# A change to a kernel

A Trainium2 kernel in raw Bass. Each change is traced through the code before it is run; then its result is given, and at the end why.

## The inputs

From the reference program:

~~~python
kernel_name = 'mk_decoder_preln_d4_seqx_r8_226d7c'
~~~

The reference program's inputs, by name, type and shape:

~~~text
x: float32 [8, 128, 256]
ctx_2048: float32 [8, 128, 256]
fside_S2_0: float32 [128]
L0_attn_w_qkv: float32 [384, 256]
L0_attn_w_proj: float32 [256, 256]
L0_attn_q_gain: float32 [16]
L0_ffn_Wr: float32 [32, 256]
L0_ffn_U: float32 [32, 256, 16]
L0_ffn_V: float32 [32, 16, 256]
L0_ffn_attr: float32 [32, 32]
L0_ffn_Wa: float32 [1, 32]
L1_attn_Wq: float32 [256, 256]
L1_attn_Wk: float32 [256, 256]
L1_attn_Wv: float32 [256, 256]
L1_attn_Wo: float32 [256, 256]
L1_attn_bank_weights: float32 [16, 4]
L1_attn_memories: float32 [4, 16, 16, 16]
L1_attn_memory_norms: float32 [4, 16, 16]
L1_xattn_Wq: float32 [256, 256]
L1_xattn_bq: float32 [256]
L1_xattn_Wkv: float32 [256, 512]
L1_xattn_bkv: float32 [512]
L1_xattn_Wp: float32 [256, 256]
L1_xattn_bp: float32 [256]
L1_ffn_gate_W_packed: int32 [2048, 128]
L1_ffn_gate_scales: float32 [2048, 8]
L1_ffn_up_W_packed: int32 [2048, 128]
L1_ffn_up_scales: float32 [2048, 8]
L1_ffn_down_W_packed: int32 [256, 1024]
L1_ffn_down_scales: float32 [256, 64]
L2_attn_w_qkv: float32 [768, 256]
L2_attn_w_out: float32 [256, 256]
L2_attn_b_out: float32 [256]
L2_xattn_k: float32 [16, 256]
L2_ffn_gate_w: float32 [704, 256]
L2_ffn_up_w: float32 [704, 256]
L2_ffn_down_w: float32 [256, 704]
L2_ffn_gate_s: float32 [704]
L2_ffn_up_s: float32 [704]
L2_ffn_down_s: float32 [256]
L3_attn_Wqkv: float32 [768, 256]
L3_attn_WO: float32 [256, 256]
L3_xattn_wq: float32 [256, 256]
L3_xattn_bq: float32 [256]
L3_xattn_wkv: float32 [512, 256]
L3_xattn_bkv: float32 [512]
L3_xattn_wp: float32 [256, 256]
L3_xattn_bp: float32 [256]
L3_ffn_w_ln1: float32 [256]
L3_ffn_wq: float32 [256, 256]
L3_ffn_bq: float32 [256]
L3_ffn_wk: float32 [256, 256]
L3_ffn_bk: float32 [256]
L3_ffn_wv: float32 [256, 256]
L3_ffn_bv: float32 [256]
L3_ffn_wo: float32 [256, 256]
L3_ffn_w_ln2: float32 [256]
L3_ffn_w_router: float32 [256, 8]
L3_ffn_w_gate_e: float32 [8, 256, 176]
L3_ffn_w_up_e: float32 [8, 256, 176]
L3_ffn_w_down_e: float32 [8, 176, 256]
L3_ffn_w_sh_gate: float32 [256, 704]
L3_ffn_w_sh_up: float32 [256, 704]
L3_ffn_w_sh_down: float32 [704, 256]
L3_ffn_w_sh_eg: float32 [256, 1]
~~~

## The kernel

This version passes the check below. Parts that the changes do not touch are left out, as marked.

~~~python
import math
from contextlib import ExitStack
import numpy as np
import concourse.bass as bass
from concourse import mybir
F32 = mybir.dt.float32
BF16 = mybir.dt.bfloat16
I32 = mybir.dt.int32
I16 = mybir.dt.int16
ALU = mybir.AluOpType
ACT = mybir.ActivationFunctionType
AX = mybir.AxisListType
P = 128
NB = 8
E = 256
H = 16
HD = 16
G = 4
TG = G * P
EC = E // P
PARTS = 6
PR = PARTS * HD
# ... lines 23 to 25 left out
BITS = 3
# ... lines 27 to 46 left out
CONSTB = [("identb", P), ("mqk", P), ("mkq", P), ("selh", H * P), ("onesb", P), ("sele", 12 * P)]
def width(pack):
    return sum(w for _, w in pack)
def kernel(**inputs):
# ... lines 51 to 88 left out
        bank=row(a["L1_attn_bank_weights"].reshape(EC, 8, 4).transpose(0, 2, 1)))
# ... lines 90 to 103 left out
    def columns(w):
        return np.concatenate([w, np.zeros(768 - 704, f)]).reshape(6, P).T
    packs["l2f"] = dict(gs=columns(a["L2_ffn_gate_s"]), us=columns(a["L2_ffn_up_s"]), ds=row(a["L2_ffn_down_s"]))
# ... lines 107 to 119 left out
    head = np.arange(H * BITS) // BITS
    cb = dict(identb=np.eye(P), mqk=np.where(p[None] > p[:, None], MASKED, 0),
              mkq=np.where(p[:, None] > p[None], MASKED, 0),
              selh=tall(np.repeat((head[:, None] == np.arange(H)[None]), P, 1).astype(f)), onesb=np.ones((P, P)),
              sele=tall((np.arange(9 * BITS)[:, None] % 9 == expert[None]).astype(f)))
# ... lines 125 to 151 left out
    out = nc.dram_tensor("out", (NB, P, E), F32, kind="ExternalOutput").ap()
# ... lines 153 to 156 left out
def decoder(nc, ap, out):
    with ExitStack() as ctx:
        def sb(name, shape, dt=F32):
            return ctx.enter_context(nc.sbuf_tensor(name, shape, dt))
        const = sb("const", [P, width(PACKS["const"])])
        constb = sb("constb", [P, width(CONSTB)], BF16)
        keep = sb("keep", [P, width(PACKS["keep"])])
        half_at = [0, max(width(PACKS[n]) for n in HALF if HALF[n] == 0)]
        arena = sb("arena", [P, half_at[1] + max(width(PACKS[n]) for n in HALF if HALF[n] == 1)])
        w3 = sb("w3", [P, 2, EC, E])
        aw_row = sb("aw_row", [P, 32])
        bank_w = sb("bank_w", [P, EC, 4, 8])
        v_scale = sb("v_scale", [P, 4])
        log255 = sb("log255", [P, 1])
        half_neg = sb("half_neg", [P, G * 32])
        KTX = sb("KTX", [P, H, NB * P], BF16)
        VX = sb("VX", [P, NB, H, 32], BF16)
        acts = sb("acts", [P, 6, G, E])
        X, XN, HN, CTX = (acts[:, i] for i in range(4))
        XT, CXT = (acts[:, 4 + i].rearrange("p g e -> p (g e)").rearrange("p (c t) -> p c t", c=EC) for i in range(2))
        O = sb("O", [P, G, E])
        scratch = sb("scratch", [P, 3, 2048])
        F, F2, PT = (scratch[:, i] for i in range(3))
        Fh = F.rearrange("p (g h d) -> p g h d", g=G, d=HD)
        F2h = F2.rearrange("p (g h d) -> p g h d", g=G, d=HD)
        V = sb("V", [P, G, H, 32])
        QS = sb("QS", [P, 2, H, PARTS, HD], BF16)
        KS = sb("KS", [P, 2, H, PARTS, HD], BF16)
        QTX = sb("QTX", [P, H, TG], BF16)
        QT, KT = (QTX[:].rearrange("p h t -> p (h t)")[:, i * 2 * H * P:(i + 1) * 2 * H * P]
                  .rearrange("p (a h t) -> p a h t", a=2, h=H) for i in range(2))
        OT = sb("OT", [P, 512])
# ... lines 189 to 198 stand in the diff
        sums = sb("sums", [P, G, H])
        small = sb("small", [P, 16, G * 32])
        mask2 = sb("mask2", [P, G, 32])
        combs = sb("combs", [P, G, BITS, 9], BF16)
        stat = sb("stat", [P, G, 6])
        mv = sb("mv", [P, G, 2])
        rstd = sb("rstd", [P, G])
        PS = ctx.enter_context(nc.psum_tensor("PS", [P, 8, 512], F32))
        f1 = nc.dram_tensor("f1_weights", (F1_CHUNKS, P, CH), F32, kind="Internal").ap()
        def psb(b, n=1):
            return PS[:, b:b + n].rearrange("p b f -> p (b f)").bitcast(BF16)
# ... lines 210 to 218 left out
        def partb(name):
            at = 0
            for n, w in CONSTB:
                if n == name:
                    break
                at += w
            return constb[:, at:at + w]
# ... lines 226 to 230 left out
        ident, identb = part("const", "ident"), partb("identb")
# ... lines 232 to 234 left out
        def S(name):
            if name not in sems:
                sems[name] = ctx.enter_context(nc.semaphore(name))
            return sems[name]
        def step(eng, ins, name):
            counts[name] = counts.get(name, 0) + 1
            ins.then_inc(S(name), 1)
            eng.wait_ge(S(name), counts[name])
        def signal(ins, name):
            counts[name] = counts.get(name, 0) + 1
            ins.then_inc(S(name), 1)
# ... lines 246 to 249 left out
        def split_steps(e, D, src, hi, mid, lo, r):
            n = len(hi.shape) - len(src.shape)
            def over(x, slots):
                return spread(x, 2, slots.shape[2]) if n else x
            first = (lambda s: s[:, :, 0]) if n else (lambda s: s)
            D(e.tensor_copy(hi, over(src, hi)))
            D(e.tensor_tensor(r, src, first(hi), ALU.subtract))
            D(e.tensor_copy(mid, over(r, mid)))
            D(e.tensor_tensor(r, r, first(mid), ALU.subtract))
            return e.tensor_copy(lo, r)
        def split_q(e, D, src, i):
# ... lines 261 to 263 left out
            return split_steps(e, D, src, t[:, :, 0:3], t[:, :, 3:5], t[:, :, 5], r)
        def split_k(e, D, src, i, rest=1):
# ... lines 266 to 268 left out
            D(split_steps(e, D, src, t[:, :, 0], t[:, :, 1], t[:, :, 2], r))
            D(e.tensor_copy(t[:, :, 3:5], t[:, :, 0:2]))
            return e.tensor_copy(t[:, :, 5], t[:, :, 0])
        def quantise(e, D, x, s, rs, amax, levels=127.0):
            D(e.tensor_reduce(amax, x, AX.X, ALU.max, apply_absolute_value=True))
            D(e.tensor_scalar(s, amax, 1.0 / levels, 1e-8, ALU.mult, ALU.max))
            D(e.reciprocal(rs, s))
            over = len(x.shape) - 1
            D(e.tensor_tensor(x, x, spread(rs, over, x.shape[-1]), ALU.mult))
# ... lines 278 to 281 left out
        qtx_flat = QTX[:].rearrange("p h t -> p (h t)").bitcast(F32)
# ... lines 283 to 289 left out
        dve_mem = dict(codes=[words(tail, 0), words(tail, 1)], scales=[words(tail, 2), words(acts_flat, 0)],
                       outs=[words(F, 0, 2), words(F2, 0, 2)], mag=words(qtx_flat, 2), sign=words(qtx_flat, 3),
                       val=words(qtx_flat, 4), over=words(PT, 0))
# ... lines 293 to 298 left out
        def decode(e, D, N, mem, i):
            c16 = mem["over"].bitcast(I16)[:, 0:W]
            mag, sign = mem["mag"].bitcast(I16), mem["sign"].bitcast(I16)
            val, over, factor = (mem[n].bitcast(BF16) for n in ("val", "over", "sign"))
            if e is nc.gpsimd:
# ... lines 304 to 312 left out
                N(e.tensor_scalar(factor, factor, 0.125, 0.5, ALU.mult, ALU.add))
            else:
                D(e.tensor_copy(c16, mem["codes"][i % 2].bitcast(I32)))
                for nib in range(2):
                    N(e.tensor_scalar(words(mag, nib), c16, 4 * nib, 7, ALU.logical_shift_right, ALU.bitwise_and))
                    (D if nib else N)(e.tensor_scalar(words(sign, nib), c16, 4 * nib + 3, 1, ALU.logical_shift_right,
                                                      ALU.bitwise_and))
                N(e.tensor_scalar(factor, sign, -1.0, 0.5, ALU.mult, ALU.add))
            N(e.tensor_scalar(over, mag, 4.0, 0.0, ALU.subtract, ALU.max))
# ... lines 322 to 326 left out
            for nib in range(2):
                v = words(val, nib)
                for m in range(2):
                    o = mem["outs"][i % 2].rearrange("p (r w) -> p r w", r=2)[:, :, m * E + nib * P:m * E + nib * P + P]
                    N(e.tensor_tensor(o, v[:, m * E:(m + 1) * E].rearrange("p (r n) -> p r n", r=2),
                                      sc[:, m * E:(m + 1) * E].rearrange("p (r n) -> p r n", r=2), ALU.mult))
                o = mem["outs"][i % 2][:, nib * W + 2 * E:nib * W + 3 * E]
                ins = e.tensor_tensor(o, v[:, 2 * E:3 * E], sc[:, 2 * E:3 * E], ALU.mult)
                if nib == 0:
                    N(ins)
            return ins
        def pool_pieces(pool, n):
            def Q(ins, name="g_pool"):
# ... lines 340 to 359 left out
        with nc.Block() as block:
# ... lines 361 to 378 left out
            def _(pe):
# ... lines 380 to 420 left out
                for b in range(NB):
# ... lines 422 to 426 left out
                    for h in range(H):
                        mm = pe.transpose(psb(4 * (b % 2), 2)[0:PR, h * P:(h + 1) * P],
                                          KS[:, b % 2, h].rearrange("p s d -> p (s d)"), identb)
                    mm.then_inc(S("p_kt"), 1)
                pe.wait_ge(S("p_vi"), 1)
                for b in range(NB):
                    if b >= 2:
                        pe.wait_ge(S("p_vx"), b - 1)
                    for c in range(4):
                        mm = pe.transpose(psb(2 + b % 2)[:, c * P:(c + 1) * P], VTI[:, c, b * P:(b + 1) * P], identb)
                    mm.then_inc(S("p_vt"), 1)
            @block.scalar
            def _(act):
                def A(ins, name="p_act"):
                    step(act, ins, name)
# ... lines 442 to 444 left out
                for i in range(4):
                    A(act.copy(CAT[:, i // 2, (i % 2) * 512:(i % 2 + 1) * 512], PS[:, 4 + i, :]), "p_ctxT")
                for t in range(8):
                    act.wait_ge(S("p_v"), t + 1)
                    A(act.activation(VT[:, t // 2, (t % 2) * 512:(t % 2 + 1) * 512], PS[:, t % 4, :], ACT.Identity,
                                     bias=pro["bv"][:, t // 2:t // 2 + 1]), "p_vT")
                act.wait_ge(S("p_small"), 1)
                A(act.activation(small[:, 0, 0:32], PS[:, 6, 0:32], ACT.Exp, scale=-1.0), "p_exp")
                act.wait_ge(S("p_bank"), 1)
                A(act.activation(small[:, 1, 0:64], small[:, 1, 0:64], ACT.Exp), "p_exp")
                for b in range(NB):
                    act.wait_ge(S("p_kt"), b + 1)
                    A(act.copy(KTX[0:PR, :, b * P:(b + 1) * P],
                               psb(4 * (b % 2), 2)[0:PR, :].rearrange("p (h t) -> p h t", h=H)), "p_kT")
                for b in range(NB):
                    act.wait_ge(S("p_vt"), b + 1)
                    A(act.copy(VX[:, b].rearrange("p h d -> p (h d)"), psb(2 + b % 2)[:, 0:512]), "p_vx")
# ... lines 462 to 473 left out
            def _(dve):
                def D(ins, name="p_dve"):
                    step(dve, ins, name)
                D(dve.memset(log255[:], math.log(255.0)))
# ... lines 478 to 498 left out
                am, s, rs = small[:, 2, 0:4], small[:, 3, 0:4], small[:, 4, 0:4]
                D(quantise(dve, D, w3n, s, rs, am))
                D(dve.tensor_tensor(w3n, w3n, spread(s, 2, E), ALU.mult), "p_w3q")
                dve.wait_ge(S("p_k"), 1)
                D(dve.tensor_tensor(KA.rearrange("p b h d -> p b (h d)"),
                                    PS[:, 4:8].rearrange("p b (a e) -> p (b a) e", a=2),
                                    spread(pro["bk"], 1, NB), ALU.add), "p_kev")
                am, s, rs = small[:, 5], small[:, 6], small[:, 7]
                KAf = KA.rearrange("p b h d -> p (b h) d")
                D(quantise(dve, D, KAf, s, rs, am))
# ... lines 509 to 515 left out
                D(dve.tensor_reduce(small[:, 8, 0:H].rearrange("p (c h) -> p c h", c=EC), bk, AX.X, ALU.max))
# ... lines 517 to 520 left out
                D(dve.tensor_reduce(small[:, 8, 0:H].rearrange("p (c h) -> p c h", c=EC), bs, AX.X, ALU.add))
# ... lines 522 to 529 left out
                for b in range(NB):
# ... lines 531 to 534 left out
                D(dve.tensor_reduce(small[:, 2, 0:4], VT, AX.X, ALU.max, apply_absolute_value=True))
                D(dve.tensor_scalar(small[:, 3, 0:4], small[:, 2, 0:4], 1.0 / 127.0, 1e-8, ALU.mult, ALU.max))
                D(dve.reciprocal(small[:, 4, 0:4], small[:, 3, 0:4]))
                D(dve.tensor_copy(v_scale[:], small[:, 3, 0:4]))
# ... lines 539 to 543 left out
                def N(ins, name="p_dve"):
                    signal(ins, name)
                for i in range(DVE_PIECES):
                    dve.wait_ge(S(f"f_ld{i % 2}"), 32 * (i // 2 + 1))
                    if i >= 2:
                        dve.wait_ge(S(f"f_st{i % 2}"), 32 * (i // 2))
                    D(decode(dve, D, N, dve_mem, i), "f_out")
# ... lines 551 to 557 stand in the diff
                 "l3a", "l3o", "l3x", "l3p", "h1", "h1o", "h2"]
        T = {n: i for i, n in enumerate(TURNS)}
        BY_NORM = {"l2o": 2, "l3o": 3, "h1o": 5}
        TIN = {n: i for i, n in enumerate(t for t in TURNS if t != "ctx" and t not in BY_NORM)}
        LINEAR = ["l0q", "l0p", "l0h", "l0v", "l1q", "l1m", "l1p", "xq", "xp", "l2q", "l2p", "l3q", "l3p", "yq", "ykv", "yp",
                  "hq", "hp", "hr"]
        L = {n: G * i for i, n in enumerate(LINEAR)}
# ... lines 565 to 573 left out
        def w3d(pk, n, c=EC):
            return packw[pk, n].rearrange("p (c n) -> p c n", c=c)
        toep = QTX[:].rearrange("p h t -> p (h t)").bitcast(F32).rearrange("p (h l) -> p h l", h=H)
        QSf = QS[:].rearrange("p a h s d -> p a h (s d)")
        KSf = KS[:].rearrange("p a h s d -> p a h (s d)")
        selh = partb("selh").rearrange("p (h t) -> p h t", h=H)
# ... lines 580 to 587 stand in the diff
        def by_sequence(tile):
            return tile.rearrange("p c (g t) -> p (c g) t", g=G)
        def conv_of(h):
# ... lines 591 to 601 stand in the diff
                @block.sync
                def _(sp):
                    xv, cv = (ap[n].rearrange("b t e -> t b e") for n in ("x", "ctx"))
                    sp.dma_start(X, xv[:, bass.ds(it * G, G), :]).then_inc(S("ld_x"), 16)
                    sp.dma_start(CTX, cv[:, bass.ds(it * G, G), :]).then_inc(S("ld_c"), 16)
                    def pack(n):
# ... lines 608 to 643 left out
                    sp.dma_start(ov[:, bass.ds(it * G, G), :], X).then_inc(S("st_x"), 16)
                    sp.wait_ge(S("st_x"), 16)
                @block.tensor
                def _(pe):
# ... lines 648 to 685 left out
                    def attention(k):
                        nk, group = KV[k], H // KV[k]
                        def turn_queries(g):
                            n = k * G + g
                            pe.wait_ge(S("a_qs"), n + 1)
                            for s in range(2):
                                if n:
                                    pe.wait_ge(S(f"a_kT{s}"), n)
                                for h in range(8):
                                    mm = pe.transpose(psb(s)[0:PR, h * P:(h + 1) * P], QSf[:, g % 2, 8 * s + h], identb)
                                mm.then_inc(S("a_qt"), 1)
                        def turn_keys(g, s):
# ... lines 698 to 703 left out
                            for h in range(nk // 2):
                                mm = pe.transpose(psb(s)[0:PR, h * P:(h + 1) * P], KSf[:, g % 2, nk // 2 * s + h],
                                                  identb)
                            mm.then_inc(S("a_kt"), 1)
                        def scores_of(c, name, product):
                            if CAUSAL[k]:
                                pe.matmul(PS[:, 4 + c], identb, spread(partb(name), 1, 4), start=True, stop=False,
                                          skip_group_check=True)
                            for j in range(4):
                                a, b = product(4 * c + j)
                                mm = pe.matmul(PS[:, 4 + c, j * P:(j + 1) * P], a, b, start=j == 0 and not CAUSAL[k],
                                               stop=True, skip_group_check=True)
                            return mm
                        def scores(g, chunks):
# ... lines 718 to 721 left out
                            for c in chunks:
                                if n:
                                    pe.wait_ge(S("a_exp"), 4 * (n - 1) + c + 1)
                                scores_of(c, "mqk", lambda h: (QT[0:PR, g % 2, h], KT[0:PR, g % 2, h // group]))\
                                    .then_inc(S("a_s"), 1)
                        def maxima(g):
# ... lines 728 to 731 left out
                            pe.transpose(psb(3)[0:H * BITS, 0:P], NMS[:].rearrange("p h b -> p (h b)"), identb)\
                              .then_inc(S("a_mt"), 1)
                        def scores_turned(g):
                            for c in range(4):
                                pe.wait_ge(S("a_read"), 4 * (k * G + g) + c + 1)
                                scores_of(c, "mkq", lambda h: (KT[0:PR, g % 2, h // group], QT[0:PR, g % 2, h]))
                        def less_maxima(g):
                            pe.wait_ge(S("a_mT"), k * G + g + 1)
                            for c in range(4):
                                for j in range(4):
                                    mm = pe.matmul(PS[:, 4 + c, j * P:(j + 1) * P], selh[:, 4 * c + j], NMT[:],
                                                   start=False, stop=True, skip_group_check=True)
                                mm.then_inc(S("a_st"), 1)
                        def values(g, c):
                            pe.wait_ge(S("a_exp"), 4 * (k * G + g) + c + 1)
                            for j in range(4):
                                h = (4 * c + j) // group
                                mm = pe.matmul(PS[32 * j:32 * j + 32, 3, c * P:(c + 1) * P], V[:, g, h],
                                               PT[:, (4 * c + j) * P:(4 * c + j + 1) * P], start=True, stop=True)
# ... lines 751 to 829 left out
                    mm.then_inc(S("slot"), 1)
# ... lines 831 to 864 left out
                    for g in range(G):
                        pe.wait_ge(S("x_qs"), g + 1)
                        if g >= 2:
                            pe.wait_ge(S("x_qT"), g - 1)
                        for h in range(H):
                            mm = pe.transpose(psb(2 * (g % 2), 2)[0:PR, h * P:(h + 1) * P], QSf[:, g % 2, h], identb)
                        mm.then_inc(S("x_qt"), 1)
# ... lines 872 to 927 stand in the diff
                        if g == 0:
                            pe.wait_ge(S("x_ov"), 4)
                        for c in range(4):
                            mm = pe.transpose(PS[:, 2 + g % 2, c * P:(c + 1) * P], XO[:, c, g * P:(g + 1) * P], ident)
                        mm.then_inc(S("x_ott"), 1)
                    turn("l1o", chunk_of(O))
# ... lines 934 to 1001 left out
                    for g in range(G):
                        mm = pe.transpose(psb(2)[0:9 * BITS, g * P:(g + 1) * P],
                                          combs[:, g].rearrange("p b e -> p (b e)"), identb)
                    mm.then_inc(S("comb_t"), 1)
                    pe.wait_ge(S("comb_T"), 1)
                    for c in range(12):
                        if c >= 4:
                            pe.wait_ge(S(f"cb{c % 2}"), c // 2 - 1)
                        pe.matmul(PS[:, c % 4], partb("sele")[:, c * P:(c + 1) * P], COMB, start=True, stop=True)\
# ... lines 1011 to 1015 left out
                def _(act):
                    def A(ins, name="act"):
                        ins.then_inc(S(name), 1)
                    def turn(name):
                        dst = CXT if name == "ctx" else XT
                        for s in range(2):
                            act.wait_ge(S("t_ps"), 2 * T[name] + s + 1)
                            A(act.copy(dst[:, :, s * 2 * P:(s + 1) * 2 * P],
                                       PS[:, s].rearrange("p (c t) -> p c t", c=EC)), "t_out")
                    def bring_values(k, name, at):
                        nk = KV[k]
                        for g in range(G):
                            act.wait_ge(S("lin"), L[name] + g + 1)
                            A(act.copy(V[:, g, 0:nk, 0:HD], at(g).rearrange("p (h d) -> p h d", d=HD)), "a_v")
                    def attention(k):
                        def bring_queries(g):
                            n = k * G + g
                            for s in range(2):
                                act.wait_ge(S("a_qt"), 2 * n + s + 1)
                                A(act.copy(QT[0:PR, g % 2, 8 * s:8 * s + 8].rearrange("p h t -> p (h t)"),
                                           psb(s)[0:PR, :]), "a_qT")
                        def bring_keys(g):
# ... lines 1038 to 1041 left out
                            A(act.copy(KT[0:PR, g % 2, 0:m].rearrange("p h t -> p (h t)"), psb(0)[0:PR, 0:m * P]), "a_kT0")
                        bring_queries(0)
                        bring_keys(0)
                        for g in range(G):
# ... lines 1046 to 1051 left out
                            for c in range(4):
                                act.wait_ge(S("a_st"), 4 * n + c + 1)
                                A(act.activation(PT[:, c * 512:(c + 1) * 512], PS[:, 4 + c], ACT.Exp), "a_exp")
# ... lines 1055 to 1057 left out
                            A(act.copy(OT[:], PS[:, 3]), "a_ot")
# ... lines 1059 to 1066 left out
                    A(act.activation(small[:, 0], small[:, 0], ACT.Exp), "slot_e")
                    act.wait_ge(S("z_t"), 1)
                    for c in range(4):
                        A(act.copy(ZT[:, c], PS[:, c]), "z_T")
                    turn("l1a")
                    for g in range(G):
                        act.wait_ge(S("sig_m"), g + 1)
                        A(act.activation(HN[:, g], HN[:, g], ACT.Exp), "sig_e")
                    turn("l1s")
                    turn("l1c")
                    turn("l1x")
                    for g in range(G):
                        act.wait_ge(S("x_qt"), g + 1)
                        A(act.copy(QTX[0:PR, :, g * P:(g + 1) * P],
                                   psb(2 * (g % 2), 2)[0:PR, :].rearrange("p (h t) -> p h t", h=H)), "x_qT")
                    def exp_rows(i):
# ... lines 1083 to 1103 stand in the diff
                            at = first + i
                            m = last_rows if i == n - 1 else P
                            act.wait_ge(S("f_gu"), at + 1)
                            gate = PS[0:m, F_UP[i % 2][0]]
                            if at:
                                act.wait_ge(S("f_in"), at)
                            if kind == 1:
                                A(act.activation(tmp[:, 0], gate, ACT.Square), "f_a")
                                act.wait_ge(S("f_c"), at + 1)
                                A(act.activation(tmp[:, 2], tmp[:, 1], ACT.Tanh, scale=0.7978845608028654), "f_b")
                            elif kind == 2:
                                A(act.activation(tmp[0:m, 0], gate, ACT.Tanh, scale=small[0:m, 15, i:i + 1]), "f_a")
                            else:
                                A(act.activation(tmp[0:m, 0], gate, ACT.Tanh, scale=0.5), "f_a")
# ... lines 1118 to 1139 left out
                    A(act.activation(small[:, 0], small[:, 0], ACT.Exp), "rt_e")
                    act.wait_ge(S("comb_t"), 1)
                    act.wait_ge(S("comb_0"), 1)
                    A(act.copy(COMB[0:9 * BITS], psb(2)[0:9 * BITS, 0:TG]), "comb_T")
                    for c in range(0, 12, 2):
                        act.wait_ge(S("cb_ps"), c + 1)
                        A(act.copy(CB[:, c], PS[:, c % 4]), "cb0")
                    ffn(F1_CHUNKS + F2_CHUNKS, F3_CHUNKS, 3, 64)
                @block.gpsimd
                def _(pool):
                    def Q(ins, name="pool"):
                        step(pool, ins, name)
# ... lines 1152 to 1199 left out
                def _(dve):
                    def D(ins, name="dve"):
                        step(dve, ins, name)
                    def N(ins, name="dve"):
                        signal(ins, name)
                    roots = [0]
                    def root_ready(ins):
                        D(ins, "var")
# ... lines 1208 to 1210 left out
                    def add_to_x(g, x, y):
                        N(dve.tensor_tensor(X[:, g], x, y, ALU.add), "x_sum")
                        for i in ([g - 1] if g else []) + ([g] if g == G - 1 else []):
                            dve.wait_ge(S("x_sum"), counts["x_sum"] - (g - i))
                            N(dve.bn_stats(stat[:, i], X[:, i]))
                        have_stats[0] = True
                    def moments(src):
# ... lines 1218 to 1220 left out
                        else:
                            for g in range(G):
                                (D if g == G - 1 else N)(dve.bn_stats(stat[:, g], src[:, g]))
                        for g in range(G):
                            (D if g == G - 1 else N)(dve.bn_aggr(mv[:, g], stat[:, g]))
                    def layer_norm(turn=True):
                        moments(X)
                        root_ready(dve.tensor_scalar(rstd[:], mv[:, :, 1], EPS, None, ALU.add))
                        for g in range(G):
                            (D if g == G - 1 else N)(dve.tensor_scalar(
                                XN[:, g], X[:, g], mv[:, g, 0:1], rstd[:, g:g + 1], ALU.subtract, ALU.mult),
                                "t_in" if turn else "dve")
                    def rms_norm(src, dst, eps, w=None):
# ... lines 1234 to 1237 left out
                        for g in range(G):
                            if w is None:
                                (D if g == G - 1 else N)(dve.tensor_scalar(dst[:, g], src[:, g], rstd[:, g:g + 1], None,
                                                                           ALU.mult), "t_in")
                            else:
                                (D if g == G - 1 else N)(dve.scalar_tensor_tensor(dst[:, g], src[:, g], rstd[:, g:g + 1],
# ... lines 1244 to 1267 left out
                    def attention(k, queries, keys, rotate=None, bring=None):
# ... lines 1269 to 1316 left out
                        for g in range(G):
                            maxima(g)
                            dve.wait_ge(S("a_mt"), k * G + g + 1)
                            D(dve.tensor_copy(NMT[0:H * BITS], psb(3)[0:H * BITS, 0:P]), "a_mT")
# ... lines 1321 to 1334 left out
                    for g in range(G):
# ... lines 1336 to 1338 left out
                        (D if g == G - 1 else N)(dve.tensor_reduce(r20[:, g], F2h[:, g, 0:20], AX.X, ALU.add))
# ... lines 1340 to 1361 left out
                    D(dve.tensor_tensor(X, X, O[:], ALU.add))
                    stage_done()
                    def top2(x, n, where):
                        m8 = [small[:, 3, 8 * g:8 * g + 8] for g in range(G)]
                        def each(f):
                            for g in range(G):
                                (D if g == G - 1 else N)(f(g))
# ... lines 1369 to 1376 left out
                    dve.wait_ge(S("slot"), 1)
# ... lines 1378 to 1383 left out
                    D(dve.tensor_reduce(small[:, 5, 0:G], sc, AX.X, ALU.add))
# ... lines 1385 to 1387 left out
                    D(dve.tensor_reduce(small[:, 5, 0:G], sc, AX.X, ALU.add))
# ... lines 1389 to 1392 left out
                    D(dve.tensor_reduce(small[:, 5, 0:G], s2, AX.X, ALU.add))
# ... lines 1394 to 1415 left out
                    for g in range(G):
                        dve.wait_ge(S("lin"), L["l1m"] + g + 1)
                        for c in range(EC):
# ... lines 1419 to 1422 left out
                            ins = dve.tensor_reduce(HN[:, g, c * P:(c + 1) * P],
                                                    tmp[:, c].rearrange("p (n f) -> p f n", n=4), AX.X, ALU.add)
                            D(ins, "t_in" if c else "dve")
# ... lines 1426 to 1430 left out
                    for g in range(G):
                        dve.wait_ge(S("lin"), L["xq"] + g + 1)
                        (D if g == G - 1 else N)(dve.tensor_tensor(q[:, g], PS[:, 4 + g, 0:E], packw["l1x", "bq"],
                                                                   ALU.add))
                    D(dve.tensor_scalar(F[:, 0:G * E], F[:, 0:G * E], 0.25, None, ALU.mult))
                    qh, scale = heads_of(F[:, 0:G * E]), small[:, 3, 0:G * H]
                    D(quantise(dve, D, qh, scale, small[:, 4, 0:G * H], small[:, 2, 0:G * H]))
                    for g in range(G):
                        D(dve.tensor_tensor(qh[:, g * H:(g + 1) * H], qh[:, g * H:(g + 1) * H],
                                            spread(scale[:, g * H:(g + 1) * H], 2, HD), ALU.mult))
# ... lines 1441 to 1494 stand in the diff
                                            spread(rs[:, g], 2, HD), ALU.mult), "t_in")
                    add_output("xp", bias=packw["l1x", "bp"])
                    stage_done()
                    def ffn(first, n, kind, last_rows=P):
                        for i in range(n):
                            at = first + i
# ... lines 1501 to 1528 left out
                    for g in range(G):
                        ffn_output(0, g, F1_CHUNKS)
                        add_to_x(g, X[:, g], PS[:, 4 + g, 0:E])
                    stage_done()
                    def heads_in(name, scale, bias=None):
                        def bring(g):
                            dve.wait_ge(S("lin"), L[name] + g + 1)
                            qk = F[:, g * 512:(g + 1) * 512]
                            if bias is None:
                                N(dve.tensor_scalar(qk[:, 0:E], PS[:, wide_at(g), 0:E], scale, None, ALU.mult))
                                D(dve.tensor_copy(qk[:, E:], PS[:, wide_at(g), E:]))
                            else:
                                N(dve.tensor_tensor(V[:, g, :, 0:HD], heads_of(PS[:, wide_at(g) + 1, 0:E]),
                                                    heads_of(bias[:, 512:]), ALU.add))
                                D(dve.tensor_tensor(qk, PS[:, wide_at(g)], bias[:, 0:512], ALU.add))
# ... lines 1544 to 1548 left out
                    add_output("l2p", bias=packw["l2a", "bo"])
# ... lines 1550 to 1552 left out
                    for h in range(H):
# ... lines 1554 to 1558 left out
                        N(dve.tensor_reduce(by_sequence(CO)[:, :, 8 * h:8 * h + 8], y.rearrange("p b i j -> p b j i"),
                                            AX.X, ALU.add))
# ... lines 1561 to 1564 left out
                    D(dve.tensor_tensor(X, X, HN, ALU.add))
                    for g in range(G):
                        dve.wait_ge(S("conv_t"), g + 1)
                        add_to_x(g, X[:, g], PS[:, 4 + g, 0:E])
# ... lines 1569 to 1574 left out
                    for g in range(G):
                        ffn_output(1, g, F1_CHUNKS + F2_CHUNKS)
                        N(dve.tensor_tensor(HN[:, g], PS[:, 4 + g, 0:E], packw["l2f", "ds"], ALU.mult))
                    dve.wait_ge(S("dve"), counts["dve"])
                    for g in range(G):
                        add_to_x(g, X[:, g], HN[:, g])
# ... lines 1581 to 1587 left out
                    def quantised(src):
                        am, sc, rs = (small[:, i, 0:G] for i in (2, 3, 4))
                        D(dve.tensor_reduce(am, src, AX.X, ALU.max, apply_absolute_value=True))
                        D(dve.tensor_scalar(sc, am, 1.0 / 127.0, 1e-8, ALU.mult, ALU.max))
                        D(dve.reciprocal(rs, sc))
                        for g0 in (0, 2):
                            for a, b, u, v in ((rs, MAGIC, ALU.mult, ALU.add), (MAGIC, 127.0, ALU.subtract, ALU.min),
                                               (-127.0, sc, ALU.max, ALU.mult)):
                                for g in (g0, g0 + 1):
                                    x, y = (i if isinstance(i, float) else i[:, g:g + 1] for i in (a, b))
                                    (D if g > g0 else N)(dve.tensor_scalar(src[:, g], src[:, g], x, y, u, v),
# ... lines 1599 to 1607 left out
                    def keys_and_values(g):
                        dve.wait_ge(S("lin"), L["ykv"] + g + 1)
                        b = packw["l3x", "bkv"]
                        N(dve.tensor_tensor(V[:, g, :, 0:HD], heads_of(PS[:, 4 + g, E:]), heads_of(b[:, E:]), ALU.add))
# ... lines 1612 to 1614 left out
                    add_output("yp", bias=packw["l3x", "bp"])
# ... lines 1616 to 1624 left out
                    D(dve.tensor_tensor(X, X, XN, ALU.add))
# ... lines 1626 to 1628 left out
                    D(dve.tensor_reduce(small[:, 4, 0:G], lg[:, :, 0:8], AX.X, ALU.max))
# ... lines 1630 to 1632 left out
                    D(dve.tensor_reduce(small[:, 5, 0:G], lg[:, :, 0:8], AX.X, ALU.add))
# ... lines 1634 to 1655 left out
~~~

## The check

Each version is built for the chip and then run in the instruction-level simulator with its race detector on. The run must end, and the outputs must be finite and agree with the reference within bounds. A version can fail by a data race, a semaphore race, a deadlock, NaN or inf, wrong values, a read of memory that it has not written, or a refusal by the build. The simulator fills memory that was never written with NaN and refuses most reads of bytes that still belong to an earlier tile.

## Change 1, to the kernel above

~~~diff
--- before.py
+++ after.py
@@ -189,10 +189,7 @@
         NM = sb("NM", [P, 2, H])
         NMS = sb("NMS", [P, H, BITS], BF16)
         NMT = sb("NMT", [P, P], BF16)
-        XNM = sb("XNM", [P, 2, G])
-        XMR = sb("XMR", [P, G])
-        XMS = sb("XMS", [P, 2, G, BITS], BF16)
-        XMT = sb("XMT", [P, 2, TG], BF16)
+        XNM = sb("XNM", [P, 4, 2])
         res = sb("res", [P, 2, 256])
         ring = sb("ring", [P, RING, CH])
         tmp = sb("tmp", [P, 4, 512])
@@ -551,7 +548,6 @@
                 dve.wait_ge(S("p_vt"), 8)
                 D(dve.memset(V[:], 0.0))
                 N(dve.memset(NMT[:], 0.0))
-                N(dve.memset(XMT[:], 0.0))
                 D(dve.memset(V[:, :, :, HD:HD + 1], 1.0))
         clear()
         TURNS = ["ctx", "l0a", "l0o", "l0f", "l1a", "l1s", "l1c", "l1x", "l1o", "l1f", "l2a", "l2o", "l2x", "l2f",
@@ -580,8 +576,9 @@
         ZT = F2.rearrange("p (c t) -> p c t", c=4)
         CB = scratch[:, 0:3].rearrange("p i f -> p (i f)").rearrange("p (c t) -> p c t", c=12)
         inter = [tmp[:, 3], OT[:]]
-        EX = PT.bitcast(I16).rearrange("p (b k t) -> p b k t", b=4, k=2)[:, 0:2]
-        EXB = PT.bitcast(BF16).rearrange("p (b k t) -> p b k t", b=4, k=2)[:, 2:4]
+        EX = PT.bitcast(I16).rearrange("p (b t) -> p b t", b=4)[:, 0:2]
+        EXT = PT.bitcast(BF16).rearrange("p (b t) -> p b t", b=4)[:, 0:2]
+        EXB = PT.bitcast(BF16).rearrange("p (b t) -> p b t", b=4)[:, 2:4]
         COMB = O[:].rearrange("p g e -> p (g e)").bitcast(BF16)[:, 0:TG]
         XO = F.rearrange("p (c t) -> p c t", c=4)
         KVC = [PT[:, i * 512:(i + 1) * 512].rearrange("p (c f) -> p c f", c=EC) for i in range(2)]
@@ -591,11 +588,12 @@
             b0 = 4 + 2 * (h % 2)
             return PS[:, b0:b0 + 2].rearrange("p b (g f) -> p (b g) f", g=G)[:, :, 0:64]
         CO = F2[:, 0:1024].rearrange("p (c t) -> p c t", c=EC)
-        JUNK = F2.bitcast(BF16)[:, 0:2048].rearrange("p (i f) -> p i f", i=2)
         def wide_at(g):
             return 2 * ((g + 1) % G)
-        ROWS = [2, 6]
-        LEAD = 6
+        SLOTS = 3
+        BY_DVE = 6 * P
+        def slot(i):
+            return PS[:, 2 + 2 * (i % SLOTS):4 + 2 * (i % SLOTS)].rearrange("p b f -> p (b f)")
         F_UP = [(0, 1), (2, 3)]
         with nc.Fori(0, NB // G) as it:
             with nc.Block() as block:
@@ -872,56 +870,41 @@
                     pe.wait_ge(S("x_qT"), G)
                     def rows(i):
                         h, g = divmod(i, G)
-                        if i >= 2:
-                            pe.wait_ge(S("x_ea"), i - 1)
+                        if i >= SLOTS:
+                            pe.wait_ge(S("x_ea"), i - SLOTS + 1)
                         for m in range(2):
-                            mm = pe.matmul(PS[:, ROWS[i % 2] + m], QTX[0:PR, h, g * P:(g + 1) * P],
+                            mm = pe.matmul(slot(i)[:, m * 512:(m + 1) * 512], QTX[0:PR, h, g * P:(g + 1) * P],
                                            KTX[0:PR, h, m * 512:(m + 1) * 512], start=True, stop=True)
                         mm.then_inc(S("x_s"), 1)
-                    def columns(i):
-                        h, q = divmod(i, 4)
-                        if q == 0:
-                            pe.wait_ge(S("x_mT"), h + 1)
-                        for m in range(2):
-                            kb = 2 * q + m
-                            if i:
-                                pe.wait_ge(S("x_eb"), 2 * i + m - 1)
-                            o = PS[:, 4 + m]
-                            pe.matmul(o, KTX[0:PR, h, kb * P:(kb + 1) * P], QTX[0:PR, h], start=True, stop=False)
-                            pe.matmul(o, partb("onesb"), XMT[:, h % 2], start=False, stop=True)\
-                              .then_inc(S("x_st"), 1)
+                    def turn_integers(i):
+                        pe.wait_ge(S("x_ea"), i + 1)
+                        if i:
+                            pe.wait_ge(S("x_bd"), i)
+                            pe.wait_ge(S("x_ba"), i)
+                        for kb in range(NB):
+                            mm = pe.transpose(psb(1)[:, kb * P:(kb + 1) * P], EXT[:, i % 2, kb * P:(kb + 1) * P], identb)
+                        mm.then_inc(S("x_t"), 1)
                     def product(i):
-                        h, q = divmod(i, 4)
+                        h, g = divmod(i, G)
                         j, c = h % 4, h // 4
-                        if i and h % 4 == 0 and q == 0:
+                        if i and h % 4 == 0 and g == 0:
                             pe.wait_ge(S("x_ov"), c)
-                        pe.wait_ge(S("x_eb16"), i + 1)
-                        for m in range(2):
-                            kb = 2 * q + m
-                            mm = pe.matmul(PS[32 * j:32 * j + 32, 0], VX[:, kb, h], EXB[:, i % 2, m],
-                                           start=kb == 0, stop=kb == NB - 1, skip_group_check=True)
+                        pe.wait_ge(S("x_bd"), i + 1)
+                        pe.wait_ge(S("x_ba"), i + 1)
+                        for kb in range(NB):
+                            mm = pe.matmul(PS[32 * j:32 * j + 32, 0, g * P:(g + 1) * P], VX[:, kb, h],
+                                           EXB[:, i % 2, kb * P:(kb + 1) * P], start=kb == 0, stop=kb == NB - 1,
+                                           skip_group_check=True)
                         mm.then_inc(S("x_pv"), 1)
-                    def head_max(h):
-                        pe.wait_ge(S("x_nm"), h + 1)
-                        if h:
-                            pe.wait_ge(S("x_mT"), h)
-                        for g in range(G):
-                            mm = pe.transpose(psb(1)[0:BITS, g * P:(g + 1) * P], XMS[:, h % 2, g], identb)
-                        mm.then_inc(S("x_mt"), 1)
-                    for i in range(LEAD):
+                    for i in range(SLOTS):
                         rows(i)
-                    head_max(0)
-                    for i in range(4 * H):
-                        h, q = divmod(i, 4)
-                        if i + LEAD < 4 * H:
-                            rows(i + LEAD)
-                        columns(i)
-                        if i >= 2:
-                            product(i - 2)
-                        if q == 2 and h + 1 < H:
-                            head_max(h + 1)
-                    product(4 * H - 2)
-                    product(4 * H - 1)
+                    for i in range(G * H):
+                        turn_integers(i)
+                        if i + SLOTS < G * H:
+                            rows(i + SLOTS)
+                        if i:
+                            product(i - 1)
+                    product(G * H - 1)
                     for g in range(G):
                         if g >= 2:
                             pe.wait_ge(S("t_in"), TIN["l1o"] * G + g - 1)
@@ -1083,21 +1066,19 @@
                         h, g = divmod(i, G)
                         act.wait_ge(S("x_m"), i + 1)
                         if i >= 2:
-                            act.wait_ge(S("x_ea"), i - 1)
-                        A(act.activation(JUNK[:, i % 2], PS[:, ROWS[i % 2]:ROWS[i % 2] + 2].rearrange("p b f -> p (b f)"), ACT.Exp,
-                                         bias=XNM[:, h % 2, g:g + 1], accum_out=sums[:, g, h:h + 1]), "x_ea")
-                    def exp_columns(i):
+                            act.wait_ge(S("x_t"), i - 1)
+                        A(act.activation(EX[:, i % 2], slot(i), ACT.Exp, bias=XNM[:, i % 4, 1:2],
+                                         accum_out=sums[:, g, h:h + 1]), "x_ea")
+                    def bring_integers(i):
+                        act.wait_ge(S("x_t"), i + 1)
                         if i >= 2:
-                            act.wait_ge(S("x_eb16"), i - 1)
-                        for m in range(2):
-                            act.wait_ge(S("x_st"), 2 * i + m + 1)
-                            A(act.activation(EX[:, i % 2, m], PS[:, 4 + m], ACT.Exp, bias=log255[:]), "x_eb")
-                    for i in range(LEAD - 1):
-                        exp_rows(i)
-                    for i in range(4 * H):
-                        if i + LEAD - 1 < 4 * H:
-                            exp_rows(i + LEAD - 1)
-                        exp_columns(i)
+                            act.wait_ge(S("x_pv"), i - 1)
+                        A(act.copy(EXB[:, i % 2, BY_DVE:], psb(1)[:, BY_DVE:].bitcast(I16)), "x_ba")
+                    exp_rows(0)
+                    for i in range(G * H):
+                        if i + 1 < G * H:
+                            exp_rows(i + 1)
+                        bring_integers(i)
                     turn("l1o")
                     def ffn(first, n, kind, last_rows=P):
                         for i in range(n):
@@ -1441,54 +1422,33 @@
                         if g >= 2:
                             dve.wait_ge(S("x_qt"), g - 1)
                         D(split_q(dve, D, qh[:, g * H:(g + 1) * H], g % 2), "x_qs")
-                    def head_max(i):
-                        h, g = divmod(i, G)
+                    def row_max(i):
                         dve.wait_ge(S("x_s"), i + 1)
-                        D(dve.tensor_reduce(XNM[:, h % 2, g:g + 1], PS[:, ROWS[i % 2]:ROWS[i % 2] + 2]
-                                            .rearrange("p b f -> p (b f)"), AX.X, ALU.max, negate=True), "x_m")
-                    def split_max(h):
-                        if h >= 2:
-                            dve.wait_ge(S("x_mt"), h - 1)
-                        m = XMS[:, h % 2]
-                        D(split_steps(dve, D, XNM[:, h % 2], m[:, :, 0], m[:, :, 1], m[:, :, 2], XMR[:]), "x_nm")
+                        if i >= 4:
+                            dve.wait_ge(S("x_ea"), i - 3)
+                        D(dve.tensor_reduce(XNM[:, i % 4, 0:1], slot(i), AX.X, ALU.max, negate=True))
+                        N(dve.tensor_scalar(XNM[:, i % 4, 1:2], XNM[:, i % 4, 0:1], math.log(255.0), None, ALU.add), "x_m")
+                    def bring_integers(i):
+                        dve.wait_ge(S("x_t"), i + 1)
+                        if i >= 2:
+                            dve.wait_ge(S("x_pv"), i - 1)
+                        N(dve.tensor_copy(EXB[:, i % 2, 0:BY_DVE], psb(1)[:, 0:BY_DVE].bitcast(I16)), "x_bd")
                     def bring_output(c):
                         dve.wait_ge(S("x_pv"), 16 * (c + 1))
-                        D(dve.tensor_scalar(XO[:, c], PS[:, 0], v_scale[:, c:c + 1], None, ALU.mult), "x_ov")
-                    def integers(i):
-                        dve.wait_ge(S("x_eb"), 2 * i + 2)
-                        if i >= 2:
-                            dve.wait_ge(S("x_pv"), i - 1)
-                        ins = dve.tensor_copy(EXB[:, i % 2].rearrange("p k t -> p (k t)"),
-                                              EX[:, i % 2].rearrange("p k t -> p (k t)"))
-                        ins.then_inc(S("x_eb16"), 1)
-                    def bring_max(h):
-                        if h >= 2:
-                            dve.wait_ge(S("x_st"), 8 * (h - 1))
-                        dve.wait_ge(S("x_mt"), h + 1)
-                        D(dve.tensor_copy(XMT[0:BITS, h % 2], psb(1)[0:BITS, 0:TG]), "x_mT")
-                    for i in range(LEAD):
-                        head_max(i)
-                        if i == G - 1:
-                            split_max(0)
-                    bring_max(0)
-                    for i in range(4 * H):
-                        h, q = divmod(i, 4)
-                        if q == 3 and h + 1 < H:
-                            bring_max(h + 1)
-                        if i + LEAD < 4 * H:
-                            head_max(i + LEAD)
-                            if (i + LEAD) % 4 == 3:
-                                split_max((i + LEAD) // 4)
-                        if i:
-                            integers(i - 1)
-                        if h and h % 4 == 0 and q == 1:
-                            bring_output(h // 4 - 1)
-                    integers(4 * H - 1)
+                        N(dve.tensor_scalar(XO[:, c], PS[:, 0], v_scale[:, c:c + 1], None, ALU.mult), "x_ov")
+                    row_max(0)
+                    row_max(1)
+                    for i in range(G * H):
+                        if i + 2 < G * H:
+                            row_max(i + 2)
+                        bring_integers(i)
+                        if i > 16 and i % 16 == 1:
+                            bring_output(i // 16 - 1)
                     bring_output(3)
                     rs = small[:, 2, 0:G * H].rearrange("p (g h) -> p g h", g=G)
                     dve.wait_ge(S("x_ea"), G * H)
                     D(dve.reciprocal(rs, sums[:]))
-                    D(dve.tensor_scalar(rs, rs, 1.0 / 255.0, 1e-8, ALU.mult, ALU.max))
+                    D(dve.tensor_scalar(rs, rs, 1e-8, None, ALU.max))
                     for g in range(G):
                         dve.wait_ge(S("x_ott"), g + 1)
                         D(dve.tensor_tensor(heads_of(O[:, g]), PS[:, 2 + g % 2].rearrange("p (h d) -> p h d", d=32)[:, :, 0:HD],
~~~

### Trace

**1. Hunks.**
- H1: `XNM` becomes `[P, 4, 2]`; `XMR`, `XMS`, `XMT` go.
- H2: the `XMT` memset goes.
- H3: `EX` (I16) and `EXT` (BF16) alias blocks 0:2 of `PT`; `EXB` takes blocks 2:4; a block is 1024 two-byte elements.
- H4: `JUNK`, `ROWS`, `LEAD` go; `SLOTS = 3`, `BY_DVE = 768`, `slot(i)` is PSUM banks 2–3, 4–5, 6–7.
- H5 (PE): `rows` writes `slot(i)`; `turn_integers` transposes `EXT` into bank 1 (`x_t`); `product` writes bank 0 per `g`; new loop.
- H6 (ACT): `exp_rows` writes `EX` with bias `XNM[:, i % 4, 1:2]`; `bring_integers` copies columns 768: of bank 1 (`x_ba`).
- H7 (DVE): `row_max`; `bring_integers` copies columns 0:768 of bank 1 (`x_bd`); `bring_output` only signals; the 1/255 factor goes.

**2. Shapes and operands.** `PT` is 2048 fp32, so 4096 two-byte elements, four blocks of 1024 = `NB * P`. `psb(1)` is 512 fp32 = 1024 bf16, and eight transposes of 128 columns fill bank 1 exactly, each run even and word-aligned. Each `rows` matmul writes 512 columns, one bank. The PSUM operands of ACT and DVE are reads; their narrow writes go to SBUF. `XNM`, `EX` and `EXB` are each written before the first read. SBUF use shrinks.

**3. Removed waits.** `x_mT`, `x_eb`, `x_st`, `x_eb16`, `x_nm`, `x_mt` lose both their increments and their waits in the printed hunks. No printed wait is left without a producer.

**4. Score slots.** Can `rows(i)` overwrite a slot still being read? `rows(3)` waits `x_ea >= 1`, the exp of trip 0 on banks 2–3. That exp waited `x_m >= 1`, which follows the `D(...)` reduce and its wait, so the DVE read is finished before ACT reads and before PE rewrites. `rows(63)` uses slot 0 and waits 61, the exp of trip 60, also slot 0. `rows(0..2)` follow `pe.wait_ge(S("x_qT"), G)`, which covers the ACT copies out of banks 0–3. The earlier DVE reads of `PS[:, 4 + g, 0:E]` precede `x_qs`, which PE waits on before its query transposes.

**5. `XNM` and `EX`.** `row_max(4)` waits `x_ea >= 1` before rewriting slot 0 of `XNM`, read by exp 0; `row_max(63)` waits 60, exp 59, slot 3. `exp_rows(2)` waits `x_t >= 1`, so transpose 0 has finished reading `EXT[:, 0]`. `turn_integers(i)` waits `x_ea >= i + 1` for the write. All three pairs are ordered.

**6. Deadlock.** PE order: rows 0–2, turn 0, rows 3, turn 1, rows 4, product 0, and so on. ACT: exp 0, exp 1, bring 0, exp 2, bring 1. DVE: max 0, 1, 2, bring 0, max 3, bring 1.
- `row_max(i+2)` needs `rows(i+2)`, issued in PE trip i−1, after turn(i−1), which needs bring(i−2) on both engines; these are earlier in both streams.
- bring(i) needs `x_pv >= i - 1`, product(i−2), issued in PE trip i−1. It needs only bring(i−2).
- Middle trip: product(16), in PE trip 17, waits `x_ov >= 1`. DVE runs `bring_output(0)` in trip 17, after `row_max(19)` and bring(17). `rows(19)` is in PE trip 16. bring(17) needs `x_t >= 18`, turn(17), ahead of product(16), and `x_pv >= 16`, product(15), in PE trip 16. `bring_output(0)` needs 16 as well, so the chain resolves.
- End: `bring_output` runs at i = 17, 33, 49, then `bring_output(3)` waits `x_pv >= 64`, reached by the final `product(63)`. `x_ov` reaches the 4 that PE waits for.

No cycle appears.

**7. Semaphore counts.** Each of these semaphores has one incrementing engine: `x_t`, `x_s`, `x_pv` PE; `x_ea`, `x_ba` ACT; `x_m`, `x_bd`, `x_ov` DVE. Each increment is attached to the producing instruction. The body of `clear()` and the per-iteration reset are left out.

**8. Bank 0.** Does `start=kb == 0` for `g = 1` damage `g = 0`? The groups run one after another: eight matmuls finish group 0 before group 1 starts. A starting matmul clears written-bits, not data, so columns 0:128 keep their sums. The DVE read in `bring_output(c)` follows all 16 products of that chunk, and the next chunk's first product waits `x_ov`, so PE and DVE never share bank 0 at once.

**9. Values.** The bias is −max + ln 255, so `EX` holds 255·exp(s − max) as integers up to 255, exact in bf16 after the copy. `accum_out` now sums 255·exp, so its reciprocal already carries 1/255, which matches the dropped factor. The transpose moves I16 patterns 0..255 typed as bf16, which are subnormals; whether they pass bit-exact, and whether the accumulator sums before the I16 conversion in the simulator, the Trainium skill does not say in so many words. Both stay open as possible value faults.

**10. Bank 1, writer against readers.** `turn_integers(i)` waits `x_bd >= i` and `x_ba >= i`, so both copies of trip i−1 are finished before PE rewrites the bank; both copies wait `x_t >= i + 1`. `EXB[:, i % 2]` is rewritten after `x_pv >= i - 1` on both engines, and product(i) waits for both copies. These pairs are ordered.

**11. Bank 1, reader against reader.** Is the ACT copy ordered with the DVE copy? ACT runs `act.copy(EXB[:, i % 2, BY_DVE:], psb(1)[:, BY_DVE:].bitcast(I16))`, bytes 1536–2047 of bank 1. DVE runs `dve.tensor_copy(EXB[:, i % 2, 0:BY_DVE], psb(1)[:, 0:BY_DVE].bitcast(I16))`, bytes 0–1535 of the same bank. Both cover all 128 partitions, so all four quadrants are shared.
- Trip 0: ACT waits `x_m >= 1`, `x_m >= 2`, then `x_t >= 1`. `x_m = 2` comes from `row_max(1)`, before the DVE copy in its stream. DVE waits `x_s >= 3`, then `x_t >= 1`.
- Trip 20: before its copy ACT waits `x_m >= 22`, from `row_max(21)` in DVE trip 19, which precedes DVE's copy 20. DVE waits `x_ea >= 19`, exp 18, which precedes ACT's copy 20.
- Trip 63: both wait `x_t >= 64` and `x_pv >= 62` only.

ACT never waits on `x_bd` and DVE never waits on `x_ba`, and the indirect waits point only at earlier instructions. One increment of `x_t` releases both copies. The Trainium skill, "PSUM — Partial Sum Buffer", states that two different engines on one bank and quadrant at once raise a collision error, ScalarE read against VectorE read included, even on disjoint columns, and that colliding readers mostly get wrong data. The split at `BY_DVE` is by address, not by bank or quadrant. This is an unordered PSUM bank conflict on every trip, from i = 0 of the first iteration.

**12. Weighing.** No printed operand calls for a refusal by the build, the waits form no cycle, and the slot, `XNM`, `EX`, `EXB` and bank 0 accesses close. The missing order in step 11 holds on every schedule and is met at the first `bring_integers`, before any output exists, so it ranks above the possible value faults of step 9. The forecast is a data race, reported as a conflict between the ACT and DVE reads of PSUM bank 1.

Verdict before the run: it fails with a data race (chance of passing: 14 in 100).

### Result

The version failed with a data race.

~~~text
PsumBankConflict: PSUM bank conflict (core 0): DVE READ(PS) and the earlier Activation READ(PS) both use PSUM bank 1, partitions 0-31, and nothing orders them: the earlier instruction is Activation instruction #160 and engine DVE is only synchronized with Activation instructions through #158.
Prior Instruction I-7309 : ACT TensorCopy wait:S[x_t]>=1 out=[dt.bfloat16@scratch_set+11008:[[12288, 128], [1, 256]]] in=[dt.int16@PS_set+1792:[[8192, 128], [1, 256]]]  update:S[x_ba]++1
Current Instruction I-9420 : DVE TensorCopy wait:S[x_t]>=1 out=[dt.bfloat16@scratch_set+10240:[[12288, 128], [1, 768]]] in=[dt.int16@PS_set+1024:[[8192, 128], [1, 768]]]  update:S[x_bd]++1
~~~

## Trying a fix

Step 11 found this fault: DVE I-9420 (columns 0:768) and the earlier ACT I-7309 (columns 768:) read bank 1 after the same `x_t >= 1`. A repair must order each pair of copies; ACT waiting for this trip's `x_bd` keeps both shares and all three slots.

~~~diff
--- before.py
+++ after.py
@@ -1072,4 +1072,5 @@
                     def bring_integers(i):
                         act.wait_ge(S("x_t"), i + 1)
+                        act.wait_ge(S("x_bd"), i + 1)
                         if i >= 2:
                             act.wait_ge(S("x_pv"), i - 1)
~~~

Within a trip the ACT copy now follows the DVE copy. The next DVE copy follows `turn_integers(i + 1)`, which waits for `x_ba >= i + 1`, so the reverse pair is ordered too. DVE's copy i needs only exp i-2, transpose i and product i-2, all ahead of ACT's new wait, so no cycle forms. Left as risks are the 16-bit patterns through the transpose, the scaled sum and the unprinted semaphore reset; they weigh less than the closed conflict. Chance of passing: 80 in 100.

The patched version passed the check.

The pass confirms that ACT's wait on `x_bd` orders the two bank 1 reads in the simulator; the patched version was not run on a chip. The patch cures the fault and gives up the overlap of the two copies within a trip. The forecast's "needs only exp i-2" is false: transpose i itself waits for `x_ea >= i + 1`, exp i. ACT issues that exp before its new wait, so no cycle follows. Nor must a repair order the copies, as the forecast says: shares in different banks or different quadrants would not collide either.

## Why change 1 failed

The rule comes from the Trainium skill, "PSUM — Partial Sum Buffer": two engines may not use one bank and quadrant at once, even as two readers on disjoint columns. On a chip, that page reports status 1004 and mostly wrong data for colliding readers when the copies overlap. Before the change, between the query copies and the turn for `l1o`, only DVE read bank 1, in `bring_max`; the integers went from `EX` to `EXB` within SBUF.

The trace in hindsight. Step 11 decided it, and it holds. One statement in step 9 is false: of the I16 patterns 0..255 read as bf16, only 1..127 are subnormals, because bf16 has seven mantissa bits; 0 is zero and 128..255 are normal numbers. It does not bear on the fault. Step 6 is also wrong that product(i−2) "needs only bring(i−2)": in PE's stream it stands behind turn(i−1), which waits for exp i−1, and products 16, 32 and 48 also wait for `x_ov`. ACT issues exp i−1 before its bring(i), so no cycle follows from that either. Step 7 noted that `clear()` and the per-iteration reset are left out and drew nothing from them. Step 9 left two value doubts: I16 patterns passing through the bf16 transpose, and what `accum_out` sums. The patched version keeps those lines and agrees with the reference, so the simulator settles both within the check's bounds. The same pass supports step 8, since `product` and `bring_output` are unchanged, again in the simulator only.

To carry over. When a PSUM evacuation is split between ScalarE and VectorE, check that the two parts lie in different banks or quadrants, or that a semaphore chain orders one copy after the other; disjoint columns of one bank and quadrant, released by the same wait, can still collide.
